# A change to a kernel

A Trainium2 kernel in Tile for eight cores. Each change is traced through the code before it is run; then its result is given, and at the end why.

## The inputs

From the reference program:

~~~python
kernel_name = 'mk_prb_d1_jaxref_r8_9a3f7e'
_drawn_inputs = setup_float32
def setup_float32(seed: int=0):
    np.random.seed(seed)
    _w = jnp.asarray
    def _L0_attn_setup():
        import jax, jax.numpy as jnp
        import numpy as np
        B, S, E, H = (4, 256, 128, 16)
        D = E // H
        def _split_heads(x):
            b, s, _ = x.shape
            return x.reshape(b, s, H, D).transpose(0, 2, 1, 3)
        key = jax.random.key(0)
        ks = jax.random.split(key, 6)
        scale = 1.0 / np.sqrt(E)
        return {'inputs': jax.random.normal(ks[0], (B, S, E), dtype=jnp.float32), 'Wq': jax.random.normal(ks[1], (E, E), dtype=jnp.float32) * scale, 'bq': jnp.zeros((E,), dtype=jnp.float32), 'Wk': jax.random.normal(ks[2], (E, E), dtype=jnp.float32) * scale, 'bk': jnp.zeros((E,), dtype=jnp.float32), 'Wv': jax.random.normal(ks[3], (E, E), dtype=jnp.float32) * scale, 'bv': jnp.zeros((E,), dtype=jnp.float32), 'Wo': jax.random.normal(ks[4], (E, E), dtype=jnp.float32) * scale, 'bo': jnp.zeros((E,), dtype=jnp.float32)}
    _L0_attn_in = _L0_attn_setup()
    def _L0_ffn_setup():
        import jax, jax.numpy as jnp
        import numpy as np
        TOP_K = 2
        key = jax.random.key(0)
        k0, k1, k2, k3, k4 = jax.random.split(key, 5)
        B, S, D, H, E = (4, 256, 128, 256, 8)
        x = jax.random.normal(k0, (B, S, D), dtype=jnp.float32)
        router_w = jax.random.normal(k1, (E, D), dtype=jnp.float32) * D ** (-0.5)
        w_gate = jax.random.normal(k2, (E, D, H), dtype=jnp.float32) * D ** (-0.5)
        w_up = jax.random.normal(k3, (E, D, H), dtype=jnp.float32) * D ** (-0.5)
        w_down = jax.random.normal(k4, (E, H, D), dtype=jnp.float32) * H ** (-0.5)
        return {'x': x, 'router_w': router_w, 'w_gate': w_gate, 'w_up': w_up, 'w_down': w_down}
    _L0_ffn_in = _L0_ffn_setup()
    _d = {'L0_attn_inputs': _L0_attn_in['inputs'], 'L0_attn_Wq': _L0_attn_in['Wq'], 'L0_attn_bq': _L0_attn_in['bq'], 'L0_attn_Wk': _L0_attn_in['Wk'], 'L0_attn_bk': _L0_attn_in['bk'], 'L0_attn_Wv': _L0_attn_in['Wv'], 'L0_attn_bv': _L0_attn_in['bv'], 'L0_attn_Wo': _L0_attn_in['Wo'], 'L0_attn_bo': _L0_attn_in['bo'], 'L0_ffn_router_w': _L0_ffn_in['router_w'], 'L0_ffn_w_gate': _L0_ffn_in['w_gate'], 'L0_ffn_w_up': _L0_ffn_in['w_up'], 'L0_ffn_w_down': _L0_ffn_in['w_down']}
    _x0 = _d['L0_attn_inputs']
    _d['L0_attn_inputs'] = jax.random.normal(jax.random.fold_in(jax.random.key(0), 1), (4, 1024, 128), dtype=_x0.dtype)
    del _x0
    return _d
def setup_float32(seed=0):
    import zlib
    import numpy as np
    out = dict(_drawn_inputs(seed))
    spreads = {'L0_attn_bq': (0.0, 0.8),
     'L0_attn_bk': (0.0, 0.8),
     'L0_attn_bv': (0.0, 0.1),
     'L0_attn_bo': (0.0, 0.1)}
    factors = {}
    for name, (base, spread) in spreads.items():
        noise = np.random.default_rng([zlib.crc32(name.encode()), seed]).standard_normal(out[name].shape)
        drawn = base * np.exp(spread * noise) if base else spread * noise
        out[name] = jnp.asarray(drawn.astype(out[name].dtype))
    for name, factor in factors.items():
        out[name] = (out[name] * factor).astype(out[name].dtype)
    return out
def setup_inputs():
    return {k: jnp.asarray(v).astype(jnp.bfloat16) for k, v in setup_float32(0).items()}
~~~

## The kernel

This version passes the check below.

~~~python
import concourse.bass as bass
from concourse import mybir
from concourse.libnrt import (
    PhysicalAddress,
    get_dma_mask_from_physical,
    logical_to_physical_core_id,
)
F32 = mybir.dt.float32
BF16 = mybir.dt.bfloat16
I32 = mybir.dt.int32
ALU = mybir.AluOpType
ACT = mybir.ActivationFunctionType
AX = mybir.AxisListType
SAFE_SCORE = 70.0
def input_shard_spec():
    return {"L0_attn_inputs": (("core_a", "core_b"), "hbm", None)}
def _constants(nc, cp):
    ident = cp.tile([128, 128], BF16, name="ident")
    nc.gpsimd.memset(ident[:], 1.0)
    nc.gpsimd.affine_select(
        out=ident[:], in_=ident[:], compare_op=ALU.is_equal, fill=0.0,
        base=0, pattern=[[-1, 128]], channel_multiplier=1,
    )
    scr = cp.tile([128, 2], F32, name="scr")
    nc.gpsimd.memset(scr[:], 1e-5)
    vext = cp.tile([128, 8, 16, 9], BF16, name="vext")
    nc.gpsimd.memset(vext[:, :, :, 8:9], 1.0)
    identf = cp.tile([128, 128], F32, name="identf")
    nc.gpsimd.tensor_copy(out=identf[:], in_=ident[:])
    recv = cp.tile([128, 8, 512], BF16, name="recv")
    nc.gpsimd.memset(recv[:, 1:8].bitcast(F32), 0.0)
    xnTo = cp.tile([128, 512], BF16, name="xnTo")
    return ident, scr, vext, recv, xnTo, identf
def kernel(tc, ins, outs):
    nc = tc.nc
    out = outs[0]
    x_in = ins["L0_attn_inputs"]
    Wq, Wk, Wv, Wo = (ins["L0_attn_" + n] for n in ("Wq", "Wk", "Wv", "Wo"))
    bq, bk, bv, bo = (ins["L0_attn_" + n] for n in ("bq", "bk", "bv", "bo"))
    rw, wg, wu, wd = (ins["L0_ffn_" + n] for n in ("router_w", "w_gate", "w_up", "w_down"))
    PE, DVE, POOL, SP, ACTE = (
        mybir.EngineType.PE,
        mybir.EngineType.DVE,
        mybir.EngineType.Pool,
        mybir.EngineType.SP,
        mybir.EngineType.Activation,
    )
    INV = 1.0 / (8.0**0.5)
    with (
        tc.sbuf_pool(name="const", bufs=1) as cp,
        tc.sbuf_pool(name="pp", bufs=3) as ppool,
        tc.sbuf_pool(name="hp", bufs=3) as hpool,
        tc.psum_pool(name="ps", bufs=1) as ps,
        tc.psum_pool(name="pw", bufs=1) as pw,
        tc.psum_pool(name="po", bufs=1) as po,
        tc.manual_schedule(),
        tc.collective(
            replica_groups=[list(range(8))],
            shared_outs=[(consts := _constants(nc, cp))[3][:], consts[4][:]], sems=4,
        ) as cc,
    ):
        ident, scr, vext, recv, xnTo, identf = consts
        xs = cp.tile([128, 4, 128], BF16, name="xs")
        nc.sync.dma_start(out=xs[:], in_=x_in[0].rearrange("(p j) d -> p j d", j=4))
        wqk = cp.tile([128, 2, 128], BF16, name="wqk")
        wg_sb = cp.tile([128, 8, 256], BF16, name="wg_sb")
        nc.sync.dma_start(out=wg_sb[:, 0:2], in_=wg[0:2].rearrange("e d h -> d e h"))
        nc.sync.dma_start(out=wqk[:, 1], in_=Wk[:, :])
        nc.sync.dma_start(out=wqk[:, 0], in_=Wq[:, :])
        bqk = cp.tile([128, 2], BF16, name="bqk")
        nc.scalar.dma_start(out=bqk[:, 0:1], in_=bq[:].unsqueeze(1))
        nc.scalar.dma_start(out=bqk[:, 1:2], in_=bk[:].unsqueeze(1))
        nc.sync.dma_start(out=wg_sb[:, 2:8], in_=wg[2:8].rearrange("e d h -> d e h"))
        wvo = cp.tile([128, 2, 128], BF16, name="wvo")
        nc.sync.dma_start(out=wvo[:, 0], in_=Wv[:, :])
        bvo_bc = cp.tile([128, 2, 128], BF16, name="bvo_bc")
        nc.sync.dma_start(out=bvo_bc[:, 0], in_=bv[:].unsqueeze(0).to_broadcast([128, 128]))
        rw_sb = cp.tile([8, 128], BF16, name="rw_sb")
        nc.sync.dma_start(out=rw_sb[:], in_=rw[:, :])
        wu_sb = cp.tile([128, 8, 256], BF16, name="wu_sb")
        nc.sync.dma_start(out=bvo_bc[:, 1], in_=bo[:].unsqueeze(0).to_broadcast([128, 128]))
        wd_sb = cp.tile([128, 8, 2, 128], BF16, name="wd_sb")
        ones = cp.tile([128, 512], BF16, name="ones")
        nc.vector.memset(ones[:], 1.0)
        bcol = cp.tile([128, 2], F32, name="bcol")
        nc.scalar.activation(scr[:, 0:1], scr[:, 1:2], ACT.Sqrt)
        idv = ident[:].rearrange("p (g s d) -> p s g d", g=2, s=8)
        km = cp.tile([128, 8], F32, name="km")
        nc.vector.tensor_reduce(out=km[:], in_=idv, axis=AX.XY, op=ALU.add)
        kone = cp.tile([128, 9], F32, name="kone")
        nc.vector.tensor_reduce(out=kone[:, 0:8], in_=idv[:, :, :, 0], axis=AX.X, op=ALU.add)
        nc.vector.tensor_copy(out=kone[:, 8:9], in_=kone[:, 0:1])
        qm = cp.tile([128, 8], F32, name="qm")
        nc.vector.tensor_scalar(
            out=qm[:], in0=kone[:, 1:9], scalar1=-1.0, scalar2=1.0, op0=ALU.mult, op1=ALU.add
        )
        blk = cp.tile([128, 16], F32, name="blk")
        nc.vector.tensor_reduce(
            out=blk[:], in_=ident[:].rearrange("p (h d) -> p h d", d=8), axis=AX.X, op=ALU.add
        )
        warm = ps.tile([128, 2, 512], F32, name="warm", offset=8192)
        for i in range(64):
            nc.tensor.matmul(warm[:, i % 2, 0:64], lhsT=ones[:, 0:128], rhs=ones[:, 0:64], start=True, stop=True)
        stats = cp.tile([128, 4, 6], F32, name="stats")
        mv = cp.tile([128, 4, 2], F32, name="mv")
        rstd = cp.tile([128, 4], F32, name="rstd")
        std = cp.tile([128, 4], F32, name="std")
        xn = cp.tile([128, 4, 128], BF16, name="xn")
        xnTm = cp.tile([128, 512], BF16, name="xnTm")
        xnT = (xnTm, xnTo)
        def ln_stats(a, b):
            for j in range(a, b):
                nc.vector.bn_stats(out=stats[:, j], in_=xs[:, j])
            for j in range(a, b):
                nc.vector.bn_aggr(out=mv[:, j], in_=stats[:, j])
            nc.scalar.activation(std[:, a:b], mv[:, a:b, 1], ACT.Sqrt, bias=scr[:, 1:2])
        def ln_apply(j):
            nc.vector.tensor_scalar(
                out=xn[:, j], in0=xs[:, j], scalar1=mv[:, j, 0:1], scalar2=rstd[:, j : j + 1],
                op0=ALU.subtract, op1=ALU.mult,
            )
        qc = cp.tile([128, 512], BF16, name="qc")
        kc = cp.tile([128, 2, 512], BF16, name="kc")
        qT = cp.tile([128, 8, 512], BF16, name="qT")
        kT = cp.tile([128, 8, 2, 512], BF16, name="kT")
        sg = cp.tile([128, 16, 512], BF16, name="sg")
        def xtrans(js, pool, tag):
            tp = pool.tile([128, len(js), 128], BF16, name="tp", tag=tag)
            for i, j in enumerate(js):
                nc.tensor.transpose(tp[:, i], xn[:, j], ident[:])
            return tp
        def proj(i, h, pool, tag):
            w = pool.tile([128, 512], F32, name="w", tag=tag)
            nc.tensor.matmul(w[:], lhsT=wqk[:, i], rhs=xnT[h][:], start=True, stop=True)
            return w
        def gate_silu(c0, nc_, t0, nt, r):
            gp = ps.tile([128, nc_, nt], F32, name="gp", offset=4096 * r)
            for c in range(c0, c0 + nc_):
                nc.tensor.matmul(
                    gp[:, c - c0], lhsT=wg_sb[:, c // 2, (c % 2) * 128 : (c % 2 + 1) * 128],
                    rhs=xnTm[:, t0 : t0 + nt], start=True, stop=True,
                )
            nc.scalar.activation(sg[:, c0 : c0 + nc_, t0 : t0 + nt], gp[:], ACT.Silu)
        def kset(s, h):
            nc.gpsimd.tensor_scalar(
                out=kT[:, s, h], in0=kc[:, h], scalar1=km[:, s : s + 1], scalar2=kone[:, s + 1 : s + 2],
                op0=ALU.mult, op1=ALU.add,
            )
        def qset(s):
            nc.gpsimd.tensor_scalar(
                out=qT[:, s], in0=qc[:], scalar1=qm[:, s : s + 1], scalar2=0.0, op0=ALU.mult, op1=ALU.add
            )
        def bias(eng, dst, w, i):
            eng.tensor_scalar(out=dst, in0=w[:], scalar1=1.0, scalar2=bcol[:, i : i + 1], op0=ALU.mult, op1=ALU.add)
        def arms():
            for arm in tc.SwitchCoreId([POOL], n=128):
                base = arm.logical - arm.logical % 8
                yield arm, arm.logical % 8, [
                    logical_to_physical_core_id(base + k, arm.node_id_4) % 128 for k in range(8)
                ]
        def swap():
            for arm, r, phys in arms():
                to = PhysicalAddress.from_phys(phys[r ^ 1], node_id=arm.node_id_4)
                cc.remote_dma(
                    xnTo[:], xnTm[:], remote_sem=cc.sems[3], pid=to.pnc, routing_id=to.rid,
                    dma_engine_mask=get_dma_mask_from_physical(phys[r], phys[r ^ 1]),
                )
                cc.wait_entry_barrier(synchronizes=[recv[:], xnTo[:]])
                cc.wait_inc(
                    cc.sems[3], get_dma_mask_from_physical(phys[r ^ 1], phys[r]).bit_count(), acquire=[xnTo[:]]
                )
        def flat(t):
            return t[:].rearrange("p j t -> p (j t)")
        xmT = cp.tile([128, 4, 128], BF16, name="xmT")
        rwT = cp.tile([128, 8], BF16, name="rwT")
        lgc = cp.tile([128, 5, 8], F32, name="lgc")
        lg = cp.tile([128, 4, 8], F32, name="lg")
        mw = cp.tile([128, 4, 8], F32, name="mw")
        mx8 = cp.tile([128, 4, 8], F32, name="mx8")
        rep = cp.tile([128, 4, 8], F32, name="rep")
        sel = cp.tile([128, 4, 8], F32, name="sel")
        th = cp.tile([128, 4, 8], F32, name="th")
        gs = cp.tile([128, 4], F32, name="gs")
        gate = cp.tile([128, 4, 8], BF16, name="gate")
        am = cp.tile([128, 3], F32, name="am")
        pr = cp.tile([128, 1], F32, name="pr")
        bmax = cp.tile([1, 1], F32, name="bmax")
        okf = cp.tile([1, 1], I32, name="okf")
        def amax(i, src):
            nc.vector.tensor_reduce(
                out=am[:, i : i + 1], in_=src, axis=AX.X, op=ALU.max, apply_absolute_value=True
            )
        def match(j):
            nc.vector.match_replace(out=rep[:, j], in_to_replace=mx8[:, j], in_values=lg[:, j], imm_value=-3.0e38)
        ln_stats(0, 2)
        ln_stats(2, 4)
        nc.scalar.copy(out=bcol[:], in_=bqk[:])
        nc.scalar.activation(scr[:, 0:1], scr[:, 1:2], ACT.Silu)
        nc.vector.reciprocal(rstd[:, 0:2], std[:, 0:2])
        ln_apply(0)
        ln_apply(1)
        nc.vector.reciprocal(rstd[:, 2:4], std[:, 2:4])
        ta = xtrans((0, 1), pw, "w")
        ln_apply(2)
        nc.vector.tensor_copy(out=xnTm[:, 0:256], in_=flat(ta))
        ln_apply(3)
        gate_silu(0, 4, 0, 256, 1)
        tb = xtrans((2, 3), po, "o")
        nc.vector.tensor_copy(out=xnTm[:, 256:512], in_=flat(tb))
        swap()
        gate_silu(0, 4, 256, 256, 2)
        ko = proj(1, 0, po, "o")
        gate_silu(4, 2, 0, 512, 0)
        cq = proj(0, 0, pw, "w")
        bias(nc.vector, kc[:, 0], ko, 1)
        bias(nc.vector, qc[:], cq, 0)
        gate_silu(6, 2, 0, 512, 1)
        nc.scalar.dma_start(out=wu_sb[:], in_=wu[:].rearrange("e d h -> d e h"))
        gate_silu(8, 2, 0, 512, 2)
        ko = proj(1, 1, po, "o")
        tr = pw.tile([128, 5, 128], BF16, name="tr", tag="w")
        for j in range(4):
            nc.tensor.transpose(tr[:, j], xs[:, j], ident[:])
        nc.tensor.transpose(tr[:, 4, 0:8], rw_sb[:], ident[0:8, 0:8])
        gate_silu(10, 2, 0, 512, 0)
        nc.scalar.dma_start(out=wd_sb[:], in_=wd[:].rearrange("e (c p) d -> p e c d", p=128))
        bias(nc.vector, kc[:, 1], ko, 1)
        nc.vector.tensor_copy(out=xmT[:], in_=tr[:, 0:4])
        nc.vector.tensor_copy(out=rwT[:], in_=tr[:, 4, 0:8])
        w = pw.tile([128, 5, 8], F32, name="w", tag="w")
        for j in range(4):
            nc.tensor.matmul(w[:, j], lhsT=xmT[:, j], rhs=rwT[:], start=True, stop=True)
        nc.tensor.matmul(w[:, 4], lhsT=ones[:, 0:128], rhs=rwT[:], start=True, stop=True)
        amax(0, qc[:])
        amax(1, kc[:, 0])
        nc.vector.tensor_copy(out=lgc[:], in_=w[:])
        amax(2, kc[:, 1])
        nc.vector.tensor_tensor(
            out=mw[:], in0=mv[:, :, 0].unsqueeze(2).to_broadcast([128, 4, 8]),
            in1=lgc[:, 4].unsqueeze(1).to_broadcast([128, 4, 8]), op=ALU.mult,
        )
        nc.vector.scalar_tensor_tensor(
            out=pr[:], in0=am[:, 1:2], scalar=am[:, 2:3], in1=am[:, 0:1], op0=ALU.max, op1=ALU.mult
        )
        nc.vector.tensor_tensor(out=lg[:], in0=lgc[:, 0:4], in1=mw[:], op=ALU.subtract)
        nc.scalar.dma_start(out=wvo[:, 1], in_=Wo[:, :])
        gate_silu(12, 2, 0, 512, 1)
        gate_silu(14, 2, 0, 512, 2)
        kset(0, 0)
        qset(0)
        kset(1, 0)
        qset(1)
        kset(0, 1)
        kset(1, 1)
        for s in range(2, 8):
            kset(s, 0)
            qset(s)
            kset(s, 1)
        def churn(at, n):
            nc.tensor.matmul(
                at[:, 0:n], lhsT=ones[:, 0:128], rhs=ones[:, 0:n], start=True, stop=True, skip_group_check=True
            )
        def vproj(h):
            w = (po if h else pw).tile([128, 512], F32, name="w", tag="o" if h else "w")
            if not h:
                for _ in range(3):
                    churn(w, 512)
            for j in range(4):
                nc.tensor.matmul(
                    w[:, j * 128 : (j + 1) * 128], lhsT=xnT[h][:, j * 128 : (j + 1) * 128], rhs=wvo[:, 0],
                    start=True, stop=True,
                )
            return w
        vw = [vproj(0)]
        bd_ps = po.tile([1, 16], F32, name="bd_ps", tag="o")
        nc.tensor.matmul(bd_ps[:], lhsT=pr[:], rhs=blk[:], start=True, stop=True)
        nc.vector.tensor_tensor(
            out=lg[:], in0=lg[:], in1=rstd[:].unsqueeze(2).to_broadcast([128, 4, 8]), op=ALU.mult
        )
        nc.vector.reduce_max(out=bmax[:], in_=bd_ps[:], axis=AX.X)
        nc.vector.tensor_scalar(out=okf[:], in0=bmax[:], scalar1=SAFE_SCORE / INV, scalar2=None, op0=ALU.is_le)
        def vbias(h, w):
            nc.vector.tensor_tensor(
                out=vext[:, 4 * h : 4 * h + 4, :, 0:8],
                in0=w[:].rearrange("p (b h d) -> p b h d", h=16, d=8),
                in1=bvo_bc[:, 0].rearrange("p (h d) -> p h d", d=8).unsqueeze(1).to_broadcast([128, 4, 16, 8]),
                op=ALU.add,
            )
        gT = cp.tile([8, 512], BF16, name="gT")
        gD = nc.dram_tensor("gD", [8, 512], BF16)
        gB = cp.tile([128, 8, 512], BF16, name="gB")
        xge = cp.tile([128, 8, 512], BF16, name="xge")
        xbo = cp.tile([128, 4, 128], F32, name="xbo")
        def gate_bc():
            w = pw.tile([128, 512], F32, name="w", tag="w")
            churn(w, 512)
            w = w[0:8]
            for j in range(4):
                nc.tensor.matmul(
                    w[:, j * 128 : (j + 1) * 128], lhsT=gate[:, j], rhs=ident[:], start=True, stop=True
                )
            nc.vector.tensor_copy(out=gT[:], in_=w)
            nc.sync.dma_start(out=gD[:], in_=gT[:])
            for e in range(0, 8, 4):
                nc.sync.dma_start(
                    out=gB[:, e : e + 4], in_=gD[e : e + 4].unsqueeze(0).to_broadcast([128, 4, 512])
                )
            nc.gpsimd.tensor_tensor(
                out=xbo[:], in0=xs[:], in1=bvo_bc[:, 1].unsqueeze(1).to_broadcast([128, 4, 128]), op=ALU.add
            )
        def scale_x(e):
            nc.vector.tensor_tensor(out=xge[:, e], in0=gB[:, e], in1=xnTm[:], op=ALU.mult)
        hT = cp.tile([128, 16, 512], BF16, name="hT")
        def up(c, n=0):
            w = pw.tile([128, 512], F32, name="w", tag="w")
            for _ in range(n):
                churn(w, 512)
            nc.tensor.matmul(
                w[:], lhsT=wu_sb[:, c // 2, (c % 2) * 128 : (c % 2 + 1) * 128],
                rhs=xnTm[:] if c < NPLAIN else xge[:, c // 2], start=True, stop=True,
            )
            nc.vector.tensor_tensor(out=hT[:, c], in0=sg[:, c], in1=w[:], op=ALU.mult)
        def scale_h(c):
            nc.gpsimd.tensor_tensor(out=hT[:, c], in0=hT[:, c], in1=gB[:, c // 2], op=ALU.mult)
        res = cp.tile([128, 4, 128], F32, name="res")
        accs = {}
        def down_mm(out, j, c, start, stop):
            nc.tensor.matmul(
                out, lhsT=hT[:, c, j * 128 : (j + 1) * 128], rhs=wd_sb[:, c // 2, c % 2],
                start=start, stop=stop, skip_group_check=True,
            )
        def down(hf, j, c, start=False, stop=False):
            if start:
                accs[hf] = pw.tile([128, 2, 128], F32, name="acc", tag="w")
            down_mm(accs[hf][:, j % 2], j, c, start, stop)
            if stop:
                nc.vector.tensor_tensor(
                    out=res[:, 2 * hf : 2 * hf + 2], in0=accs[hf][:], in1=xbo[:, 2 * hf : 2 * hf + 2], op=ALU.add
                )
        def down_o(c):
            down_mm(o_ps[0][:, 288:416], 0, c, False, False)
        def down_o_end():
            nc.vector.tensor_tensor(out=xbo[:, 0], in0=o_ps[0][:, 288:416], in1=xbo[:, 0], op=ALU.add)
        nc.scalar.activation(scr[:, 0:1], scr[:, 1:2], ACT.Exp)
        nc.scalar.activation(th[:], lg[:], ACT.Tanh, scale=0.5)
        NPLAIN = 5
        vw.append(vproj(1))
        vbias(0, vw[0])
        pieces = [(slice(0, 2), slice(0, 128)), (slice(2, 4), slice(0, 64)), (slice(2, 4), slice(64, 128))]
        sizes = [256, 128, 128]
        pairs = [(p, s, kb) for p in range(3) for s in range(8) for kb in range(8)]
        steps = []
        while pairs:
            n = (2 if len(steps) % 2 or len(pairs) == 4 else 4) * 256 // sizes[pairs[0][0]]
            steps.append(pairs[:n])
            pairs = pairs[n:]
        NS = len(steps)
        def place(k):
            w = [i * sizes[p] for i, (p, *_) in enumerate(steps[k])]
            n = (w[-1] + 512) // 512
            return [tuple((g * n + c // 512, c % 512) for g in range(2)) for c in w], 2 * n
        o_ps = {}
        outb = cp.tile([128, 4, 128], BF16, name="outb")
        at = cp.tile([128, 4, 16, 8], BF16, name="at")
        atT = cp.tile([128, 4, 128], BF16, name="atT")
        def scores(k, st=None):
            at, nb = place(k)
            st = st or ps.tile([128, nb, 512], F32, name="st", offset=8192 if k % 2 else 0)
            for (p, s, kb), ats in zip(steps[k], at):
                tiles, rows = pieces[p]
                for g, (u, c) in enumerate(ats):
                    nc.tensor.matmul(
                        st[:, u, c : c + sizes[p]].rearrange("p (j r) -> p j r", j=2),
                        lhsT=kT[64 * g : 64 * g + 64, s, kb // 4, (kb % 4) * 128 : (kb % 4 + 1) * 128],
                        rhs=qT[64 * g : 64 * g + 64, s].rearrange("p (j r) -> p j r", j=4)[:, tiles, rows],
                        start=True, stop=True,
                    )
            return st
        ahead_st = [scores(0), scores(1)]
        ok = nc.values_load(okf[0:1, 0:1], engines=[PE, DVE], min_val=0, max_val=1)
        with tc.If(ok == 0, preferred_fallthrough_block=False):
            for j in range(4):
                nm = hpool.tile([128, 8, 2, 64], BF16, name="nm")
                nc.vector.memset(nm[:], 0.0)
                for h in range(16):
                    g, s = divmod(h, 8)
                    r = 8 * ((s + 1) % 8)
                    sc = ahead_st[0][:, 2 * (h % 2) : 2 * (h % 2) + 2]
                    for kk in range(2):
                        nc.tensor.matmul(
                            sc[:, kk],
                            lhsT=qT[64 * g : 64 * g + 64, s, j * 128 : (j + 1) * 128],
                            rhs=kT[64 * g : 64 * g + 64, s, kk],
                            start=True, stop=True,
                        )
                    nc.vector.tensor_reduce(
                        out=nm[:, s, g, r : r + 1], in_=sc, axis=AX.XY, op=ALU.max, negate=True,
                    )
                nt = ahead_st[1][:, 0].bitcast(BF16).rearrange("p (s t) -> p s t", s=8)
                for s in range(8):
                    nc.tensor.transpose(nt[:, s], nm[:, s].rearrange("p g c -> p (g c)"), ident[:])
                nc.vector.tensor_tensor(
                    out=qT[:, :, j * 128 : (j + 1) * 128], in0=qT[:, :, j * 128 : (j + 1) * 128],
                    in1=nt, op=ALU.add,
                )
            for k, st in enumerate(ahead_st):
                scores(k, st)
        def pvmul(pair, pts):
            p, s, kb = pair
            nj, j0 = sizes[p] // 128, (0, 2, 3)[p]
            fresh = p not in o_ps
            if fresh:
                o_ps[p] = po.tile([128, 512], F32, name="o_ps", tag="o")
            o4 = o_ps[p][:, 0 : 144 * nj].rearrange("p (j h d) -> p j h d", j=nj, h=16)
            for g in range(2):
                h = 8 * g + s
                for j in range(nj):
                    nc.tensor.matmul(
                        o4[:, j, h], lhsT=pts[g][:, j * 128 : (j + 1) * 128], rhs=vext[:, kb, h],
                        start=fresh, stop=(s == 7 and kb == 7 and g == 1 and j == nj - 1),
                        skip_group_check=True,
                    )
                    fresh = False
            if s % 2 and kb == 7:
                o = o_ps[p][:, 0 : 144 * nj].rearrange("p (x f t d) -> p x f t d", f=4, t=2, d=9)[:, :, s // 2]
                a = at[:, j0 : j0 + nj].rearrange("p j h d -> p (j h d)").rearrange(
                    "p (x f t d) -> p x f t d", f=4, t=2, d=8
                )[:, :, s // 2]
                rl = hpool.tile([128, 2 * nj, 2, 1], F32, name="rl")
                nc.vector.reciprocal(rl[:], o[:, :, :, 8:9])
                nc.vector.tensor_tensor(
                    out=a, in0=o[:, :, :, 0:8], in1=rl[:].to_broadcast([128, 2 * nj, 2, 8]), op=ALU.mult
                )
                if p == 0 and s == 7:
                    down_o_end()
        def attr(p):
            j0, nj = (0, 2, 3)[p], sizes[p] // 128
            atp = pw.tile([128, nj, 128], BF16, name="atp", tag="w")
            for j in range(nj):
                nc.tensor.transpose(atp[:, j], at[:, j0 + j].rearrange("p h d -> p (h d)"), ident[:])
            nc.vector.tensor_copy(out=atT[:, j0 : j0 + nj], in_=atp[:])
        def finish(p):
            tiles, rows = pieces[p]
            q0, n = (0, 256, 384)[p], sizes[p] // 2
            aT = atT[:].rearrange("p j t -> p (j t)")
            w = pw.tile([128, 2, 128], F32, name="w", tag="w")
            for j in range(2):
                nc.tensor.matmul(
                    w[rows, j], lhsT=aT[:, q0 + j * n : q0 + (j + 1) * n], rhs=wvo[:, 1], start=True, stop=True
                )
            nc.vector.tensor_tensor(out=outb[rows, tiles], in0=w[rows], in1=res[rows, tiles], op=ALU.add)
        def finish_base():
            rows = pieces[2][1]
            last = [ps.tile([128, 128], F32, name="last", offset=4096 + 2048 * j) for j in range(2)]
            for j in range(2):
                nc.tensor.matmul(
                    last[j][rows], lhsT=identf[:, rows], rhs=res[:, 2 + j], start=True, stop=False
                )
            return last
        def finish_last(last):
            rows = pieces[2][1]
            aT = atT[:].rearrange("p j t -> p (j t)")
            for j in range(2):
                nc.tensor.matmul(
                    last[j][rows], lhsT=aT[:, 384 + j * 64 : 448 + j * 64], rhs=wvo[:, 1],
                    start=False, stop=True,
                )
            nc.vector.tensor_copy(out=outb[rows, 2], in_=last[0][rows])
            nc.scalar.copy(out=outb[rows, 3], in_=last[1][rows])
        ov = out[:].rearrange("b (h p j) d -> p (b h) (j d)", h=2, p=128, j=4)
        def gather(p):
            tiles, rows = pieces[p]
            cols = slice(tiles.start * 128, tiles.stop * 128)
            mine = outb[:].rearrange("p j d -> p (j d)")[rows, cols]
            nc.sync.dma_start(out=ov[rows, 0, cols], in_=mine)
            for arm, r, phys in arms():
                masks = [get_dma_mask_from_physical(phys[k], phys[0]) for k in range(8)]
                if r == 0:
                    cc.wait_inc(
                        cc.sems[p], sum(m.bit_count() for m in masks[1:]), acquire=[recv[rows, :, cols]]
                    )
                else:
                    to = PhysicalAddress.from_phys(phys[0], node_id=arm.node_id_4)
                    cc.remote_dma(
                        recv[rows, r, cols], mine,
                        remote_sem=cc.sems[p], pid=to.pnc, routing_id=to.rid, dma_engine_mask=masks[r],
                    )
            cuts = (64, 112, 128) if p == 2 else (rows.start, rows.stop)
            for lo, hi in zip(cuts, cuts[1:]):
                nc.sync.dma_start(out=ov[lo:hi, 1:8, cols], in_=recv[lo:hi, 1:8, cols])
        def gates():
            for j in range(4):
                nc.vector.max(out=mx8[:, j], in_=lg[:, j])
            nc.vector.memset(mx8[:, :, 2:8], 3.0e38)
            for j in range(4):
                match(j)
            nc.vector.tensor_scalar(out=th[:], in0=th[:], scalar1=1.0, scalar2=0.5, op0=ALU.add, op1=ALU.mult)
            nc.vector.tensor_tensor(out=sel[:], in0=rep[:], in1=lg[:], op=ALU.not_equal)
            vbias(1, vw[1])
            nc.vector.tensor_tensor(out=th[:], in0=th[:], in1=sel[:], op=ALU.mult)
            nc.vector.reduce_sum(out=gs[:], in_=th[:], axis=AX.X)
            nc.vector.tensor_scalar_add(gs[:], gs[:], 1e-10)
            nc.vector.reciprocal(gs[:], gs[:])
            nc.vector.tensor_tensor(
                out=gate[:], in0=th[:], in1=gs[:].unsqueeze(2).to_broadcast([128, 4, 8]), op=ALU.mult
            )
        def idle(*ns):
            w = pw.tile([128, 512], F32, name="w", tag="w")
            for n in ns:
                churn(w, n)
        late = {
            0: [(up, 0, 4)],
            1: [(idle, 512)],
            2: [(gate_bc,)],
            3: [(up, 1)],
            4: [(up, 2)],
            5: [(up, 3)],
            6: [(up, 4)],
            7: [(idle, 384)],
            8: [(scale_x, 2), (scale_x, 3), (up, 5)],
            9: [(scale_h, c) for c in range(NPLAIN)] + [(up, 6)],
            10: [(scale_x, e) for e in range(4, 8)] + [(idle, 384)],
            15: [(idle, 384)],
        }
        for c, k in zip(range(7, 16), (11, 12, 13, 14, 16, 17, 18, 19, 20)):
            late[k] = [(up, c)]
        ahead = (6, 7, 8, 9, 10, 0, 1, 2)
        early = {13 + i: [(down_o, c)] for i, c in enumerate(ahead)}
        side = []
        for hf in range(2):
            units = [(j, c) for c in range(16) for j in (2 * hf, 2 * hf + 1) if j or c not in ahead]
            side += [(down, hf, j, c, i == 0, i == len(units) - 1) for i, (j, c) in enumerate(units)]
            side += ["next", (attr, hf), "next", (finish, hf), (gather, hf), "next"]
        def run(items, budget):
            while items and budget > 0:
                it = items.pop(0)
                if it == "next":
                    return
                it[0](*it[1:])
                budget -= it[0] is down
        gates()
        todo = []
        for k in range(NS):
            st = ahead_st[k]
            where, n = place(k)
            pt = ppool.tile([128, n, 512], BF16, name="pt", tag="p%d" % (k % 2))
            nc.scalar.activation(pt[:], st[:, 0:n], ACT.Exp, scale=INV)
            if 1 <= k < NS - 1:
                ahead_st.append(scores(k + 1))
            for f, *a in early.get(k, []):
                f(*a)
            while todo:
                pair, pts = todo.pop(0)
                pvmul(pair, pts)
                if pair[1] % 2 and pair[2] == 7:
                    break
            for pair, w in zip(steps[k], where):
                todo.append((pair, [pt[:, u, c : c + sizes[pair[0]]] for u, c in w]))
            for f, *a in late.get(k, []):
                f(*a)
            if k == NS - 2:
                base = finish_base()
            if k >= 21:
                if k < NS - 2 and (not side or type(side[0]) is not tuple or side[0][0] is not down):
                    idle(512)
                run(side, 3 if k % 2 else 5)
        assert not side
        for pair, pts in todo:
            pvmul(pair, pts)
        attr(2)
        finish_last(base)
        gather(2)
~~~

## The check

Each version is built for the chip and then run in the instruction-level simulator with its race detector on. The run must end, and the outputs must be finite and agree with the reference within bounds. A version can fail by a data race, a semaphore race, a deadlock, NaN or inf, wrong values, a read of memory that it has not written, or a refusal by the build. The simulator fills memory that was never written with NaN and refuses most reads of bytes that still belong to an earlier tile. Tile gives a tile its slot at its first write; tiles of one tag take their slots in the order in which the code first writes them, while other ready work may be reordered; a deadlock over slots is found when the kernel is built.

## Change 1, to the kernel above

~~~diff
--- before.py
+++ after.py
@@ -25,12 +25,10 @@
     nc.gpsimd.memset(scr[:], 1e-5)
     vext = cp.tile([128, 8, 16, 9], BF16, name="vext")
     nc.gpsimd.memset(vext[:, :, :, 8:9], 1.0)
-    identf = cp.tile([128, 128], F32, name="identf")
-    nc.gpsimd.tensor_copy(out=identf[:], in_=ident[:])
     recv = cp.tile([128, 8, 512], BF16, name="recv")
     nc.gpsimd.memset(recv[:, 1:8].bitcast(F32), 0.0)
     xnTo = cp.tile([128, 512], BF16, name="xnTo")
-    return ident, scr, vext, recv, xnTo, identf
+    return ident, scr, vext, recv, xnTo
 def kernel(tc, ins, outs):
     nc = tc.nc
     out = outs[0]
@@ -59,7 +57,7 @@
             shared_outs=[(consts := _constants(nc, cp))[3][:], consts[4][:]], sems=4,
         ) as cc,
     ):
-        ident, scr, vext, recv, xnTo, identf = consts
+        ident, scr, vext, recv, xnTo = consts
         xs = cp.tile([128, 4, 128], BF16, name="xs")
         nc.sync.dma_start(out=xs[:], in_=x_in[0].rearrange("(p j) d -> p j d", j=4))
         wqk = cp.tile([128, 2, 128], BF16, name="wqk")
@@ -449,13 +447,18 @@
                     w[rows, j], lhsT=aT[:, q0 + j * n : q0 + (j + 1) * n], rhs=wvo[:, 1], start=True, stop=True
                 )
             nc.vector.tensor_tensor(out=outb[rows, tiles], in0=w[rows], in1=res[rows, tiles], op=ALU.add)
+        rhl = cp.tile([128, 2, 2, 128], BF16, name="rhl")
+        def split():
+            nc.vector.tensor_copy(out=rhl[:, 0], in_=res[:, 2:4])
+            nc.vector.tensor_tensor(out=rhl[:, 1], in0=res[:, 2:4], in1=rhl[:, 0], op=ALU.subtract)
         def finish_base():
             rows = pieces[2][1]
             last = [ps.tile([128, 128], F32, name="last", offset=4096 + 2048 * j) for j in range(2)]
             for j in range(2):
-                nc.tensor.matmul(
-                    last[j][rows], lhsT=identf[:, rows], rhs=res[:, 2 + j], start=True, stop=False
-                )
+                for i in range(2):
+                    nc.tensor.matmul(
+                        last[j][rows], lhsT=ident[:, rows], rhs=rhl[:, i, j], start=i == 0, stop=False
+                    )
             return last
         def finish_last(last):
             rows = pieces[2][1]
@@ -530,7 +533,7 @@
         for hf in range(2):
             units = [(j, c) for c in range(16) for j in (2 * hf, 2 * hf + 1) if j or c not in ahead]
             side += [(down, hf, j, c, i == 0, i == len(units) - 1) for i, (j, c) in enumerate(units)]
-            side += ["next", (attr, hf), "next", (finish, hf), (gather, hf), "next"]
+            side += [(split,)] * hf + ["next", (attr, hf), "next", (finish, hf), (gather, hf), "next"]
         def run(items, budget):
             while items and budget > 0:
                 it = items.pop(0)
~~~

### Trace

1. The hunks in order.
 - `_constants`: drops `identf` (128x128 F32, 512 B per partition) and its Pool `tensor_copy`; the returned tuple goes from six to five entries.
 - `shared_outs` context line: `consts[3]`, `consts[4]` are unchanged in text.
 - Unpacking: five names.
 - New tile `rhl` [128,2,2,128] BF16 (1024 B per partition, pool `const`, its own tag), and `split()`: two DVE instructions reading `res[:, 2:4]` and writing `rhl`.
 - `finish_base`: per `j`, two bf16 matmuls (`ident[:, rows]`, `rhl[:, i, j]`) instead of one fp32 matmul, into `last[j][rows]`, PSUM offsets 4096 and 6144.
 - `side`: `[(split,)] * hf` is placed before the first "next" of half 1.

2. Tuple indices. The return is `ident, scr, vext, recv, xnTo`: index 3 is `recv`, index 4 is `xnTo`. The removed name was last, so `consts[3]`, `consts[4]` still name the shared buffers. The other use of `identf` was in `finish_base`, which is rewritten. No remaining line names it. Closed by the return line.

3. Symmetric addresses of `recv` and `xnTo` across cores: every core runs the same program, so a shift of 512 B is the same everywhere. `identf` was allocated ahead of `recv`; its removal moves both equally. Space: const grows by 1024 − 512 = 512 B, small.

4. The removed Pool copy. Did anything wait through it? It read `ident` and wrote only `identf`. The memset of `recv[:, 1:8]` follows on Pool and does not touch `ident`. The entry barrier names `synchronizes=[recv[:], xnTo[:]]`, neither of which the copy wrote. No wait depends on it.

5. Operand legality of `split`. First: `tensor_copy(out=rhl[:, 0], in_=res[:, 2:4])`; `rhl[:, 0]` is [128,2,128] bf16, `res[:, 2:4]` is [128,2,128] fp32. Shapes agree; both in SBUF. Second: in0 `res[:, 2:4]` fp32, in1 `rhl[:, 0]` bf16, out `rhl[:, 1]` bf16. Both inputs start at partition 0, so the differing-quadrant rule of the Trainium skill's VectorE page is not met. Mixed dtypes already appear in this kernel's DVE op with `sg` bf16 and PSUM fp32. The in1 read follows a DVE write of the same bytes: the skill warns DRAIN does not make that safe, but Tile records the RAW dependency and emits the semaphore.
 The output `rhl[:, 1]` is disjoint from `rhl[:, 0]`, so there is no overlap.

6. Who writes `res[:, 2:4]` before `split`? `down(hf=1, ..., stop=True)` writes `res[:, 2*hf : 2*hf+2]`, that is `res[:, 2:4]`. In `side`, half 1's units come first, the last with `i == len(units)-1` so `stop` is True; then `(split,)`. For hf=0, `[(split,)] * 0` is empty. So `split` is traced once, after the write.

7. Is `split` traced before `finish_base` at k = NS−2? NS: sizes 256: 64 pairs, with n alternating 4, 2: even steps 4, odd 2. Ten and a half cycles: steps 0..20 take 11·4 + 10·2 = 64. So piece 0 ends exactly at k=20, at which point `len(pairs)==4` matters: before k=20, 60 are consumed and 4 are left of piece 0, but `pairs` still holds 128 others. Step 21 is odd: n = 2·2 = 4; step 22: 8. Pieces 1 and 2 have 128 pairs; 4+8 = 12 per two steps. Ten cycles give 120, leaving 8 at step 41. Step 41 odd: takes 4, leaving 4. Step 42: `len(pairs)==4`, n=4. So NS = 43, last k=42, and NS−2 = 41.
 The piece boundary: piece 1 has 64 = 5·12 + 4, ending at step 31; step 32 starts piece 2. No step mixes pieces.

8. `run` from k=21, budgets odd 3, even 5. Half 0 units: j=0 skips 8 `ahead`, so 32−8 = 24. Half 1: 32.
 k=21: 3; 22: 8; 23: 11; 24: 16; 25: 19; 26: 24, budget 5 ends exactly at unit 24. k=27: "next" pops and returns. k=28: `attr(0)`, then "next" returns. k=29: `finish(0)`, `gather(0)`, "next". k=30: 5; 31: 8; 32: 13; 33: 16; 34: 21; 35: 24; 36: 29; k=37: 3 → 32, budget 0, loop ends. The stop has written `res`. k=38: formerly "next" was popped at once; now `split` runs (budget stays 5, as only `down` spends it), then "next" returns. k=39: `attr(1)`, "next". k=40: `finish(1)`, `gather(1)`, "next". k=41: nothing. `side` is empty, and the assert holds. The number of calls used is unchanged since `split` shares a call with the "next".
 Thus `split` is traced at k=38 and `finish_base` at k=41. The order holds.

9. The `idle` condition: `not side or type(side[0]) is not tuple or side[0][0] is not down`. At k=38 `side[0]` was "next" (not a tuple, so idle), now `(split,)`, a tuple whose head is not `down`: idle too. `idle` allocates `pw` tag "w" after acc's reader traced at k=37, as before. `it[0](*it[1:])` with `(split,)` calls `split()` with no arguments. Fine.

10. `split` as closure: defined inside `kernel` before `side` is built, in the same scope as `res`. `slice`/`split` names clash? `pieces` uses `slice`; `split` is otherwise unused. Closed.

11. PSUM slots of `last`. Offsets 4096 and 6144 are banks 2 and 3. `scores` at even k uses offset 0, odd 8192. Steps from 33 with 4 pairs at 128 columns: n = 1, nb = 2, banks 4–5. Even with 8 pairs: w[-1]+512 = 896+512 = 1408, //512 = 2, nb = 4, banks 0–3. Step 40: 8 pairs, banks 0–3. Step 42: 4 pairs, 2 banks, 0–1. At k=41, `scores(42)` is traced first, then `finish_base` takes banks 2–3, after step 40's Exp has read `st`. This placement is unmoved. Each `last` tile holds one bank.

12. Accumulation and matmul shapes. `rows` is 64:128. lhsT `ident[:, 64:128]` is [128,64] bf16, rhs `rhl[:, i, j]` is [128,128] bf16, out `last[j][64:128]` is [64,128]. Start partition 64 is the column tile, as for `finish_last`. Flags: i=0 start True, i=1 start False, then `finish_last` start False, stop True. The start clears the bank's bits for quadrants 2–3; each bank holds one group, so no other start intrudes. Order on TensorE is program order.
 Does the group check refuse an intermediate stop=False matmul? The group is already left open until `finish_last`; one more middle matmul is the Trainium skill's "neither" row in the PSUM page's flag list.
 Both operands are bf16, so no fp32/bf16 mixing occurs.

13. Values. The identity selects rows 64..127: out[m] = rhl[64+m]. Sum hi+lo recovers `res` to about 16 mantissa bits, far finer than the bf16 `outb`. Index order: `rhl[:, i, j]` with i the hi/lo part, j the tile 2+j; `split` writes `rhl[:, 0]` = res[2], res[3] along the second axis. They match.
 Does a low-precision check refuse bf16 output of a subtract? `vbias` writes bf16 from a DVE `tensor_tensor` add, and this is elementwise, not a reduction or accumulation.

14. Does anything rewrite `res[:, 2:4]` or `rhl` after? `finish(1)` only reads `res[rows, tiles]`, with rows 0:64. No second `split`. `rhl` is written once. DVE queue placement: at k=38 `split` waits only on DVE's own result; no cycle with PE or slots arises, since it takes no pool slot in rotation.

15. Weighing: no fault found. The riskiest new access is the PE read of `rhl[:, i, j]` at k=41, closed by `split` traced at k=38 after the `stop` unit of half 1. A small residue remains for builder rules not shown. The forecast is a pass.

Verdict before the run: it passes the check (chance of passing: 95 in 100).

### Result

The version passed the check.

## Why change 1 passed

A near version read memory that it had not written, or went out of bounds:

~~~text
concourse.bass_interp.WorkerFailure: Worker process crashed during simulation: 1 (exit code 1), 2 (exit code 1), 3 (exit code 1), 4 (exit code 1), 5 (exit code 1), 6 (exit code 1), 7 (exit code 1), 8 (exit code 1)
Worker 1 raised RuntimeError: Attempt to read data for sbuf tensor rhl_931 (id: 65) accessed memory that's uninitialized
(The other workers' errors are in this exception's `raised`, and on stderr.)
~~~

From that version to this one:

~~~diff
--- before.py
+++ after.py
@@ -534,5 +534,5 @@
             units = [(j, c) for c in range(16) for j in (2 * hf, 2 * hf + 1) if j or c not in ahead]
             side += [(down, hf, j, c, i == 0, i == len(units) - 1) for i, (j, c) in enumerate(units)]
-            side += ["next", (attr, hf), "next", (finish, hf), (gather, hf), "next"] + [(split,)] * hf
+            side += [(split,)] * hf + ["next", (attr, hf), "next", (finish, hf), (gather, hf), "next"]
         def run(items, budget):
             while items and budget > 0:
~~~

The place most easily broken is the PE read of `rhl[:, i, j]` in `finish_base`. Only `split()` writes those bytes, and `finish_base` is called from a fixed place: `if k == NS - 2`, with NS = 43, so k = 41, and in that trip it comes before `run(side, ...)`.

In the passing version `[(split,)] * hf` stands directly behind half 1's units. Half 1 has 32 of them, taken from k = 30 in calls of 5 and 3; the last, whose `stop` writes `res[:, 2:4]`, is traced at k = 37. `split` is popped at k = 38, three trips ahead of the reader, and Tile can record the read after the write.

The near version puts `split` behind the last "next". Then k = 38 takes a "next", k = 39 `attr`, k = 40 `finish`, `gather` and that last "next", so `split` is popped only at k = 41, after `finish_base` of the same trip. The matmuls are traced before any write of `rhl` exists. The message names `rhl_931` as uninitialized, and `finish_base` holds the only reads outside `split`.

The rule comes from the code and the message: a read traced before its only write has no producer to wait for.

On a chip. No chip run of this version is shown, and a pass in the simulator leaves that open.

The trace in hindsight. The forecast was right. Steps 7 and 8 decided it: NS = 43, half 1's `stop` unit at k = 37, `split` at k = 38, `finish_base` at k = 41. All of these recount correctly, as do the 24 and 32 units and the banks of step 11.



Step 13's doubt about a low-precision refusal and step 12's about the group check turned on checks that are not printed; the pass settles both for this version. Step 3 assumed how removing `identf` moves the shared buffers, without a printed line, and the run raised nothing against it.

To carry over. When a new producer is put into a budgeted work list while its consumer is called at a fixed trip, count the trip in which each is traced, and within one trip check which call stands first.
